# Cosine attention: compute only the upper block triangle, mirror it by PE transposes, and take the row sums from an extra matmul column

A Trainium2 kernel in raw Bass, reviewed for correctness before it was run.

## The reference

~~~python
import numpy as np
import jax
import jax.numpy as jnp
def _softmax(x, axis=-1):
    return jax.nn.softmax(x, axis=axis)
def _gelu(x):
    return jax.nn.gelu(x, approximate=True)
def _silu(x):
    return jax.nn.silu(x)
def _sigmoid(x):
    return jax.nn.sigmoid(x)
def _layernorm(x, axis=-1, eps=1e-05):
    m = jnp.mean(x, axis=axis, keepdims=True)
    v = jnp.var(x, axis=axis, keepdims=True)
    return (x - m) / jnp.sqrt(v + eps)
def _scatter_add(tgt, idx, src, axis=0):
    return tgt.at[idx].add(src)
def _segment_sum(src, seg, n):
    return jax.ops.segment_sum(src, seg, n)
kernel_name = 'mk_audio_tower_d1_tok_audfeat1024_r4_bd32a4'
def setup_inputs(seed: int=0):
    np.random.seed(seed)
    _w = jnp.asarray
    def _rec_inputs():
        import jax
        import jax.numpy as jnp
        _rk = jax.random.key(seed)
        x = -0.000212499 + 0.999965 * jax.random.normal(jax.random.fold_in(_rk, 1), (16, 375, 256), jnp.float32)
        return x
    x = _rec_inputs()
    def _L0_tok_setup():
        import jax, jax.numpy as jnp
        import numpy as np
        NUM_PATCHES = 196
        key = jax.random.key(seed)
        k1, k2, k3 = jax.random.split(key, 3)
        B, D = (128, 256)
        X = jax.random.normal(k1, (B, 1 + NUM_PATCHES, D), dtype=jnp.float32)
        W = jax.random.normal(k2, (2 * D, D), dtype=jnp.float32) * (1.0 / np.sqrt(2 * D))
        b = jax.random.normal(k3, (D,), dtype=jnp.float32) * 0.01
        return {'X': X, 'W': W, 'b': b}
    _L0_tok_all = _L0_tok_setup()
    _L0_tok_in = {k: v for k, v in _L0_tok_all.items() if k in ('W', 'b')}
    del _L0_tok_all
    def _L0_attn_setup():
        import jax, jax.numpy as jnp
        import numpy as np
        EPS = 1e-08
        key = jax.random.key(seed)
        x = jax.random.normal(key, (64, 200, 256), dtype=jnp.float32)
        return {'x': x}
    _L0_attn_all = _L0_attn_setup()
    _L0_attn_in = {k: v for k, v in _L0_attn_all.items() if k in ()}
    del _L0_attn_all
    def _L0_ffn_setup():
        import jax, jax.numpy as jnp
        import numpy as np
        B, T, C, D = (2, 1024, 256, 128)
        E = 8
        MIN_E = 2
        EPS = 1e-12
        NEG = -1000000000.0
        def _xavier(key, shape, fan_in, fan_out):
            bound = (6.0 / (fan_in + fan_out)) ** 0.5
            return jax.random.uniform(key, shape, jnp.float32, -bound, bound)
        def _forward(hidden_states, sim_matrix, gates, q_proj, k_proj, v_proj, o_proj):
            b, t, c = hidden_states.shape
            x = hidden_states.reshape(b * t, c)
            xn = x / jnp.maximum(jnp.linalg.norm(x, axis=-1, keepdims=True), EPS)
            sn = sim_matrix / jnp.maximum(jnp.linalg.norm(sim_matrix, axis=0, keepdims=True), EPS)
            logits = xn @ sn - jax.nn.sigmoid(gates)
            gated = jax.nn.relu(logits)
            mask = (gated > 0).astype(logits.dtype)
            inactive = jnp.sum(mask, axis=1) == 0
            top_idx = jax.lax.top_k(logits, MIN_E)[1]
            n = mask.shape[0]
            fb = jnp.zeros_like(mask).at[jnp.arange(n)[:, None], top_idx].set(1.0)
            mask = jnp.where(inactive[:, None] & (fb > 0), 1.0, mask)
            masked_logits = jnp.where(mask > 0, gated, NEG)
            routing_weights = jax.nn.softmax(masked_logits, axis=-1)
            m = jax.lax.stop_gradient(mask)
            q = jnp.einsum('tc,ecd,te->td', x, q_proj, m)
            k = jnp.einsum('tc,ecd,te->td', x, k_proj, m)
            v = jnp.einsum('tc,ecd,te->td', x, v_proj, m)
            qh = q.reshape(b, t, D)
            kh = k.reshape(b, t, D)
            vh = v.reshape(b, t, D)
            scores = jnp.einsum('bqd,bkd->bqk', qh, kh) / jnp.sqrt(jnp.asarray(D, qh.dtype))
            causal = jnp.tril(jnp.ones((t, t), bool))
            scores = jnp.where(causal, scores, jnp.finfo(scores.dtype).min)
            attn = jax.nn.softmax(scores, axis=-1)
            attn_out = jnp.einsum('bqk,bkd->bqd', attn, vh).reshape(b * t, D)
            final = jnp.einsum('td,edc,te->tc', attn_out, o_proj, m * routing_weights)
            return final.reshape(b, t, c)
        key = jax.random.key(seed)
        k = jax.random.split(key, 6)
        hidden_states = jax.random.normal(k[0], (B, T, C), jnp.float32)
        sim_matrix = jax.random.normal(k[1], (C, E), jnp.float32)
        gates = jnp.zeros((E,), jnp.float32)
        q_proj = _xavier(k[2], (E, C, D), C, D)
        k_proj = _xavier(k[3], (E, C, D), C, D)
        v_proj = _xavier(k[4], (E, C, D), C, D)
        o_proj = _xavier(k[5], (E, D, C), D, C)
        return dict(hidden_states=hidden_states, sim_matrix=sim_matrix, gates=gates, q_proj=q_proj, k_proj=k_proj, v_proj=v_proj, o_proj=o_proj)
    _L0_ffn_all = _L0_ffn_setup()
    _L0_ffn_in = {k: v for k, v in _L0_ffn_all.items() if k in ('sim_matrix', 'gates', 'q_proj', 'k_proj', 'v_proj', 'o_proj')}
    del _L0_ffn_all
    return {'x': x, 'L0_tok_W': _L0_tok_in['W'], 'L0_tok_b': _L0_tok_in['b'], 'L0_ffn_sim_matrix': _L0_ffn_in['sim_matrix'], 'L0_ffn_gates': _L0_ffn_in['gates'], 'L0_ffn_q_proj': _L0_ffn_in['q_proj'], 'L0_ffn_k_proj': _L0_ffn_in['k_proj'], 'L0_ffn_v_proj': _L0_ffn_in['v_proj'], 'L0_ffn_o_proj': _L0_ffn_in['o_proj']}
def reference(x, L0_tok_W, L0_tok_b, L0_ffn_sim_matrix, L0_ffn_gates, L0_ffn_q_proj, L0_ffn_k_proj, L0_ffn_v_proj, L0_ffn_o_proj):
    import jax
    import jax.numpy as jnp
    def _L0_tok_ref(X, W, b):
        import jax, jax.numpy as jnp
        import numpy as np
        NUM_PATCHES = 196
        D = X.shape[-1]
        readout = X[:, :1, :]
        other = X[:, 1:, :]
        W_other, W_read = (W[:D], W[D:])
        proj = jnp.einsum('bpd,de->bpe', other, W_other) + jnp.einsum('bod,de->boe', readout, W_read) + b
        return jax.nn.gelu(proj, approximate=False)
    def _L0_attn_ref(x):
        import jax, jax.numpy as jnp
        import numpy as np
        EPS = 1e-08
        norms = jnp.linalg.norm(x, axis=-1)
        dots = jnp.einsum('bil,bjl->bij', x, x)
        sim = dots / jnp.maximum(norms[:, :, None] * norms[:, None, :], EPS)
        atten = jax.nn.softmax(sim, axis=-1)
        out = jnp.einsum('bij,bjl->bil', atten, x) + x
        return out
    def _L0_ffn_ref(hidden_states, sim_matrix, gates, q_proj, k_proj, v_proj, o_proj):
        import jax, jax.numpy as jnp
        import numpy as np
        B, T, C, D = (2, 1024, 256, 128)
        E = 8
        MIN_E = 2
        EPS = 1e-12
        NEG = -1000000000.0
        def _xavier(key, shape, fan_in, fan_out):
            bound = (6.0 / (fan_in + fan_out)) ** 0.5
            return jax.random.uniform(key, shape, jnp.float32, -bound, bound)
        def _forward(hidden_states, sim_matrix, gates, q_proj, k_proj, v_proj, o_proj):
            b, t, c = hidden_states.shape
            x = hidden_states.reshape(b * t, c)
            xn = x / jnp.maximum(jnp.linalg.norm(x, axis=-1, keepdims=True), EPS)
            sn = sim_matrix / jnp.maximum(jnp.linalg.norm(sim_matrix, axis=0, keepdims=True), EPS)
            logits = xn @ sn - jax.nn.sigmoid(gates)
            gated = jax.nn.relu(logits)
            mask = (gated > 0).astype(logits.dtype)
            inactive = jnp.sum(mask, axis=1) == 0
            top_idx = jax.lax.top_k(logits, MIN_E)[1]
            n = mask.shape[0]
            fb = jnp.zeros_like(mask).at[jnp.arange(n)[:, None], top_idx].set(1.0)
            mask = jnp.where(inactive[:, None] & (fb > 0), 1.0, mask)
            masked_logits = jnp.where(mask > 0, gated, NEG)
            routing_weights = jax.nn.softmax(masked_logits, axis=-1)
            m = jax.lax.stop_gradient(mask)
            q = jnp.einsum('tc,ecd,te->td', x, q_proj, m)
            k = jnp.einsum('tc,ecd,te->td', x, k_proj, m)
            v = jnp.einsum('tc,ecd,te->td', x, v_proj, m)
            qh = q.reshape(b, t, D)
            kh = k.reshape(b, t, D)
            vh = v.reshape(b, t, D)
            scores = jnp.einsum('bqd,bkd->bqk', qh, kh) / jnp.sqrt(jnp.asarray(D, qh.dtype))
            causal = jnp.tril(jnp.ones((t, t), bool))
            scores = jnp.where(causal, scores, jnp.finfo(scores.dtype).min)
            attn = jax.nn.softmax(scores, axis=-1)
            attn_out = jnp.einsum('bqk,bkd->bqd', attn, vh).reshape(b * t, D)
            final = jnp.einsum('td,edc,te->tc', attn_out, o_proj, m * routing_weights)
            return final.reshape(b, t, c)
        return _forward(hidden_states, sim_matrix, gates, q_proj, k_proj, v_proj, o_proj)
    h = _L0_tok_ref(x, L0_tok_W, L0_tok_b)
    h = h + _L0_attn_ref(_layernorm(h, axis=-1))
    h = h + _L0_ffn_ref(_layernorm(h, axis=-1), L0_ffn_sim_matrix, L0_ffn_gates, L0_ffn_q_proj, L0_ffn_k_proj, L0_ffn_v_proj, L0_ffn_o_proj)
    return h
_drawn_inputs = setup_inputs
def setup_inputs(seed=0):
    import zlib
    import numpy as np
    out = dict(_drawn_inputs(seed))
    spreads = {'L0_ffn_gates': (0.0, 0.1)}
    factors = {}
    for name, (base, spread) in spreads.items():
        noise = np.random.default_rng([zlib.crc32(name.encode()), seed]).standard_normal(out[name].shape)
        drawn = base * np.exp(spread * noise) if base else spread * noise
        out[name] = jnp.asarray(drawn.astype(out[name].dtype))
    for name, factor in factors.items():
        out[name] = (out[name] * factor).astype(out[name].dtype)
    return out
~~~

## The kernel before

This version passed the check below.

Parts that the change does not touch are left out, as marked.

~~~python
import math
from contextlib import ExitStack
import concourse.bass as bass
from concourse import mybir
P = 128
ALU = mybir.AluOpType
ACT = mybir.ActivationFunctionType
F32 = mybir.dt.float32
F16 = mybir.dt.float16
AX_X = mybir.AxisListType.X
X_SCALE = 2.0 ** 6
LN_SCALE = 2.0 ** 11
W_SCALE = 2.0 ** 8
R_SCALE = 2.0 ** 4
Q_SCALE = 2.0 ** 4
P_SCALE = 2.0 ** 13
LN_EPS = 1e-5
COS_EPS = 1e-8
NORM_EPS = 1e-12
MASKED = -1e30
def audio_tower_kernel(nc, x, tok_w, tok_b, sim_matrix, gates, q_proj, k_proj, v_proj, o_proj, out):
    B, T1, C = x.shape
    T = T1 - 1
    E, _, D = q_proj.shape
    NT = -(-T // P)
    TP = NT * P
    LAST = T - (NT - 1) * P
    NC = C // P
    PAIRS = NT * E // 2
    KEYS = [min((i + 1) * P, T) for i in range(NT)]
    S_OFF = [P * i * (i + 1) // 2 for i in range(NT)]
    PT_OFF = [sum(TP - P * jj for jj in range(j)) for j in range(NT)]
    PW = S_OFF[-1] + TP
    SCORE_SCALE = 1.0 / (Q_SCALE * Q_SCALE * math.sqrt(D))
    LOG_P = math.log(P_SCALE)
    with ExitStack() as ctx:
        def sb(name, shape, dt=F32):
            return ctx.enter_context(nc.sbuf_tensor(name, shape, dt))
        def sem(name):
            return ctx.enter_context(nc.semaphore(name))
# ... lines 41 to 59 left out
            names = "abcd"[:len(dims)]
            sizes = {k: n for k, n in zip(names[1:], dims[1:])}
            return flat.rearrange(f"p ({' '.join(names)}) -> p {' '.join(names)}", **sizes)
        xin = part(region_c, 0, 2, NT, C)
        xinT = sb("xinT", [P, 2, 2, NC, TP], F16)
        stats = [sb(f"stats{n}", [P, NT, 6]) for n in (1, 2)]
        moments = [sb(f"moments{n}", [P, NT, 2]) for n in (1, 2)]
        small = [sb(f"small{n}", [P, 6, NT]) for n in (1, 2)]
        xs = [part(region_b, n * NT * C, NT, C) for n in (0, 1)]
        xhl = [sb(f"xhl{n}", [P, 2, NT, C], F16) for n in (1, 2)]
        xT = [sb(f"xT{n}", [P, 2, NC, TP], F16) for n in (1, 2)]
        rnorm_row = sb("rnorm_row", [P, TP])
        inv_norms = part(region_a, 0, NT, TP)
        cosine = part(region_a, NT * TP, NT, T)
        exp1 = part(region_a, 2 * NT * TP, NT, T)
        exp1_hl = sb("exp1_hl", [P, 2, NT, TP], F16)
        sum1 = sb("sum1", [P, NT])
        sum1_scaled = sb("sum1_scaled", [P, NT])
        inv_sum1 = sb("inv_sum1", [P, NT])
        hx_scaled = part(region_b, 2 * NT * C, NT, C)
        hx = part(region_b, 3 * NT * C, NT, C)
        logit_parts = sb("logit_parts", [P, NT, 2 * E])
        lg = sb("lg", [P, 10, NT, E])
        cmp = sb("cmp", [P, 4, NT, E * E])
        row3 = sb("row3", [P, 6, NT])
        mask16 = sb("mask16", [P, NT, E], F16)
        maskT = sb("maskT", [E, TP], F16)
# ... lines 87 to 116 left out
        RR = 32 + B
# ... lines 118 to 124 left out
        d_rnorm = nc.dram_tensor("d_rnorm", [B, TP], F32, kind="Internal").ap()
        d_mask = nc.dram_tensor("d_mask", [B, E * TP], F16, kind="Internal").ap()
        bank = [ctx.enter_context(nc.psum_tensor(f"bank{i}", [P, 512], F32)) for i in range(8)]
# ... lines 128 to 170 left out
        s_turned1_hi = sem("turned1_hi")
        s_turned1_lo = sem("turned1_lo")
        s_T1_hi = sem("T1_hi")
        s_T1_lo = sem("T1_lo")
        s_rn_stored = sem("rn_stored")
        s_rn_loaded = sem("rn_loaded")
        s_invn_ready = sem("invn_ready")
        s_dots_done = sem("dots_done")
        s_cos_ready = sem("cos_ready")
        s_exp1_full = sem("exp1_full")
        s_exp1_hi = sem("exp1_hi")
        s_exp1_lo = sem("exp1_lo")
        s_sum1_s = sem("sum1_s")
        s_sum1_i = sem("sum1_i")
        s_att_done = sem("att_done")
        s_hx_s = sem("hx_s")
        s_hx_ready = sem("hx_ready")
        s_h2_ready = sem("h2_ready")
        s_stats2 = sem("stats2")
        s_moments2 = sem("moments2")
        s_scale2 = sem("scale2")
        s_xs2 = sem("xs2")
# ... lines 193 to 249 left out
        LOADS = 2
# ... lines 251 to 263 left out
        RP = 8
# ... lines 265 to 344 left out
        def _(pool):
            g = nc.gpsimd
            g.memset(ident[:, :], 0.0).then_inc(s_setup_pool, 1)
            pool.wait_ge(s_setup_pool, 1).then_inc(s_pool_passed, 1)
            g.affine_select(out=ident[:, :], in_=ident[:, :], compare_op=ALU.not_equal, fill=1.0, base=0,
                            pattern=[[-1, P]], channel_multiplier=1).then_inc(s_setup_pool, 1)
            pool.wait_ge(s_setup_pool, 2).then_inc(s_pool_passed, 1)
            g.tensor_copy(ident16[:, :], ident[:, :]).then_inc(s_consts, 1)
            g.memset(pick32[:, :], 0.0).then_inc(s_picked, 1)
            pool.wait_ge(s_picked, 1).then_inc(s_pool_passed, 1)
            for n, first in enumerate((0, 32)):
                g.affine_select(out=pick32[:, :], in_=pick32[:, :], compare_op=ALU.not_equal,
                                fill=X_SCALE * W_SCALE / R_SCALE, base=-first, pattern=[[-1, B]],
                                channel_multiplier=1).then_inc(s_picked, 1)
                pool.wait_ge(s_picked, n + 2).then_inc(s_pool_passed, 1)
            g.tensor_copy(pick[:, :, :].rearrange("p b o -> p (b o)"), pick32[:, :]).then_inc(s_picked, 1)
            g.memset(ones[:, :], 1.0)
            g.memset(p_half[:, :], 0.5)
            g.memset(m_half[:, :], -0.5)
            g.memset(log_p[:, :], LOG_P)
            g.memset(causal[:, :], 0.0)
            for b in (qT, kT, vT, aoT):
                g.memset(b[:, :, :], 0.0)
            g.memset(exp2_hl[:, :, :], 0.0)
            g.memset(exp1_hl[:, :, :, :], 0.0)
            g.memset(lower[:, :, :], 1.0).then_inc(s_setup_pool, 1)
            pool.wait_ge(s_setup_pool, 3).then_inc(s_pool_passed, 1)
            g.affine_select(out=causal[:, TP - P:TP], in_=causal[:, TP - P:TP], compare_op=ALU.is_ge, fill=MASKED,
                            base=0, pattern=[[-1, P]], channel_multiplier=1)
            g.affine_select(out=lower[:, :, :], in_=lower[:, :, :], compare_op=ALU.is_gt, fill=0.0,
                            base=0, pattern=[[1, E], [-1, E]], channel_multiplier=0).then_inc(s_consts, 1)
            pool.wait_ge(s_setup_dve, 7).then_inc(s_pool_passed, 1)
            g.tensor_tensor(sim_norm[:, 1, :], sim_norm[:, 0, :],
                            p_half[:, 0:1].broadcast_to([P, E]), ALU.pow).then_inc(s_setup_pool, 1)
            def norm_rows(n, b, scale, floor):
                sm, v, chain = small[n], moments[n][:, :, 1], (s_pool1, s_pool2)[n]
                per = 5
                pool.wait_ge((s_moments1, s_moments2)[n], NT * (b + 1)).then_inc(s_pool_passed, 1)
                g.tensor_scalar(sm[:, 0, :], v, LN_EPS, None, ALU.add).then_inc(chain, 1)
                pool.wait_ge(chain, per * b + 1).then_inc(s_pool_passed, 1)
                g.tensor_tensor(sm[:, 1, :], sm[:, 0, :], m_half[:, :], ALU.pow).then_inc(chain, 1)
                pool.wait_ge(chain, per * b + 2).then_inc(s_pool_passed, 1)
                g.tensor_scalar(sm[:, 4, :], sm[:, 1, :], LN_SCALE, None, ALU.mult).then_inc((s_scale1, s_scale2)[n], 1)
                g.tensor_tensor(sm[:, 2, :], v, sm[:, 1, :], ALU.mult).then_inc(chain, 1)
                pool.wait_ge(chain, per * b + 3).then_inc(s_pool_passed, 1)
                g.tensor_tensor(sm[:, 3, :], sm[:, 2, :], sm[:, 1, :], ALU.mult).then_inc(chain, 1)
                pool.wait_ge(chain, per * b + 4).then_inc(s_pool_passed, 1)
                g.tensor_scalar(sm[:, 2, :], sm[:, 3, :], C * scale, floor * scale, ALU.mult, ALU.max).then_inc(chain, 1)
                pool.wait_ge(chain, per * b + 5).then_inc(s_pool_passed, 1)
                if n == 0 and later(b):
                    pool.wait_ge(s_rn_stored, 16 * b).then_inc(s_pool_passed, 1)
                    pool.wait_ge(s_invn_ready, NT * b).then_inc(s_pool_passed, 1)
                g.tensor_tensor(sm[:, 5, :], sm[:, 2, :], m_half[:, :], ALU.pow).then_inc((s_rnorm1, s_rnorm2)[n], 1)
            def low_1(b):
                pool.wait_ge(s_hi1, b + 1).then_inc(s_pool_passed, 1)
                if later(b):
                    pool.wait_ge(s_att_done, NT * b).then_inc(s_pool_passed, 1)
                g.tensor_tensor(xhl[0][:, 1, :, :], xs[0][:, :, :], xhl[0][:, 0, :, :],
                                ALU.subtract).then_inc(s_lo1, 1)
            def route_weights(b):
                at = [0]
                per = 6
                def after(ins):
                    ins.then_inc(s_weigh_pool, 1)
                    at[0] += 1
                    pool.wait_ge(s_weigh_pool, per * b + at[0]).then_inc(s_pool_passed, 1)
                mask = lg[:, 8, :, :]
                pool.wait_ge(s_mask_ready, 2 * (b + 1)).then_inc(s_pool_passed, 1)
# ... lines 413 to 423 left out
            def add_tile(n, t):
                buf, per = t % 2, 2 * NT
                pool.wait_ge(s_pair_scaled, PAIRS * n + (t + 1) * (E // 2)).then_inc(s_pool_passed, 1)
                g.tensor_tensor(prod_sum[:, 0:2, :], prod[:, buf, 0:2, :], prod[:, buf, 2:4, :],
                                ALU.add).then_inc(s_tile_summed, 1)
                pool.wait_ge(s_tile_summed, per * n + 2 * t + 1).then_inc(s_pool_passed, 1)
                g.tensor_tensor(prod_sum[:, 2, :], prod_sum[:, 0, :], prod_sum[:, 1, :], ALU.add).then_inc(s_tile_summed, 1)
                pool.wait_ge(s_tile_summed, per * n + 2 * t + 2).then_inc(s_pool_passed, 1)
                pool.wait_ge(s_pair_added, PAIRS * n + (t + 1) * (E // 2)).then_inc(s_pool_passed, 1)
                g.tensor_tensor(h[:, n, t, :], prod_sum[:, 2, :], h[:, n, t, :], ALU.add).then_inc(s_tile_ready, 1)
            def rest_of_residual(f):
                if later(f):
                    pool.wait_ge(s_h2_ready, NT * f).then_inc(s_pool_passed, 1)
                g.tensor_scalar(hx_scaled[:, :, :], xs[0][:, :, :], 1.0 / LN_SCALE, None, ALU.mult).then_inc(s_hx_s, 1)
                pool.wait_ge(s_hx_s, f + 1).then_inc(s_pool_passed, 1)
                g.tensor_tensor(hx[:, :, :], hx_scaled[:, :, :], h[:, f, :, :], ALU.add).then_inc(s_hx_ready, 1)
            def spread_norms(b):
                pool.wait_ge(s_rn_loaded, 16 * (b + 1)).then_inc(s_pool_passed, 1)
                if later(b):
                    pool.wait_ge(s_cos_ready, NT * b).then_inc(s_pool_passed, 1)
                for t in range(NT):
                    g.tensor_scalar(inv_norms[:, t, :].rearrange("p (a b) -> p a b", a=NT),
                                    rnorm_row[:, :].rearrange("p (b a) -> p a b", a=NT), small[0][:, 5, t:t + 1],
                                    1.0 / COS_EPS, ALU.mult, ALU.min).then_inc(s_invn_ready, 1)
            def low_probs(n):
                if later(n):
                    pool.wait_ge(s_pT_lo_turned, n).then_inc(s_pool_passed, 1)
                for i in range(NT):
                    pool.wait_ge(s_exp2_hi, NT * n + i + 1).then_inc(s_pool_passed, 1)
                    sl = slice(S_OFF[i], S_OFF[i] + KEYS[i])
                    done = g.tensor_tensor(exp2_hl[:, 1, sl], exp2[:, sl], exp2_hl[:, 0, sl], ALU.subtract)
                done.then_inc(s_exp2_lo, 1)
# ... lines 456 to 491 left out
        def _(act):
# ... lines 493 to 504 left out
            def split_in(b, par):
                for c in range(NC):
                    act.wait_ge(s_in_turned, NC * b + c + 1)
                    if c == 0 and (not isinstance(b, int) or b >= 2):
                        act.wait_ge(s_tok_done, b - 1)
                    a.activation(xinT[:, par, 0, c, :], bank[2 + c][:, 0:TP], ACT.Copy, scale=X_SCALE).then_inc(s_in_hi, 1)
            def gelu(b):
                act.wait_ge(s_tok_first, b + 1)
                a.activation(h[:, b, 0:NT - 1, :], bank[0][:, :].rearrange("p (t c) -> p t c", t=NT - 1), ACT.Gelu,
                             scale=1.0 / (X_SCALE * W_SCALE)).then_inc(s_h_first, 1)
                act.wait_ge(s_tok_done, b + 1)
                a.activation(h[0:LAST, b, NT - 1, :], bank[1][0:LAST, 0:C], ACT.Gelu,
                             scale=1.0 / (X_SCALE * W_SCALE)).then_inc(s_h_ready, 1)
            def slot(b, par, piece=None):
                if b is not B - 1:
                    split_in(b + 1, 1 - par)
                if piece is not None:
                    a.activation(qkv_pieces(w_qkv_hi)[:, piece, :], qkv_pieces(stage)[:, piece, :], ACT.Copy,
                                 scale=W_SCALE).then_inc(s_w_hi, 1)
                gelu(b)
            def high(n, b):
                act.wait_ge((s_xs1, s_xs2)[n], NT * (b + 1))
                if later(b):
                    act.wait_ge((s_att_done, s_turned2_hi)[n], (NT, 1)[n] * b)
                a.activation(xhl[n][:, 0, :, :], xs[n][:, :, :], ACT.Copy).then_inc((s_hi1, s_hi2)[n], 1)
            def head_high(dst, src, done, count, ready, waits, scale):
                act.wait_ge(done, count)
                for q, v in waits:
                    act.wait_ge(q, v)
                a.activation(dst[:, 0, 0:T], src[:, 0:T], ACT.Copy, scale=scale).then_inc(ready, 1)
            qkv_out = 1.0 / (LN_SCALE * W_SCALE) * Q_SCALE
            def turned_rows(f):
                act.wait_ge(s_turned1_hi, f + 1)
                if later(f):
                    act.wait_ge(s_dots_done, NT * f)
                a.activation(xT[0][:, 0, :, :].rearrange("p c t -> p (c t)"), as16(turn[0], NC * TP),
                             ACT.Copy).then_inc(s_T1_hi, 1)
                act.wait_ge(s_turned1_lo, f + 1)
                a.activation(xT[0][:, 1, :, :].rearrange("p c t -> p (c t)"), as16(turn[1], NC * TP),
                             ACT.Copy).then_inc(s_T1_lo, 1)
            def exp_cosines(f):
                for t in range(NT):
                    act.wait_ge(s_cos_ready, NT * f + t + 1)
                    if t == 0 and later(f):
                        act.wait_ge(s_exp1_lo, NT * f)
                        act.wait_ge(s_att_done, NT * f)
                        act.wait_ge(s_sum1_s, f)
                    a.activation(exp1[:, t, :], cosine[:, t, :], ACT.Exp, bias=log_p[:, :],
                                 scale=1.0 / (LN_SCALE * LN_SCALE),
                                 accum_out=sum1[:, t:t + 1]).then_inc(s_exp1_full, 1)
                    a.activation(exp1_hl[:, 0, t, 0:T], cosine[:, t, :], ACT.Exp, bias=log_p[:, :],
                                 scale=1.0 / (LN_SCALE * LN_SCALE)).then_inc(s_exp1_hi, 1)
            def turned_rows_2(f):
                act.wait_ge(s_turned2_hi, f + 1)
                if later(f):
                    act.wait_ge(s_xm_ready, E * f)
                a.activation(xT[1][:, 0, :, :].rearrange("p c t -> p (c t)"), as16(turn[0], NC * TP),
                             ACT.Copy).then_inc(s_T2_hi, 1)
            def turned_mask(f):
                act.wait_ge(s_mask_turned, f + 1)
                if later(f):
                    act.wait_ge(s_mask_stored, 16 * f)
                a.activation(maskT[:, :], as16(turn[1], TP)[0:E, :], ACT.Copy).then_inc(s_mask_row, 1)
            def route_exp(f):
                act.wait_ge(s_weigh_pool, 6 * f + 4)
                a.activation(lg[:, 7, :, :], lg[:, 6, :, :], ACT.Exp).then_inc(s_route_exp, 1)
            def negate_max(n):
                act.wait_ge(s_scores_out, NT * (n + 1))
                a.activation(neg_max[:, :], row_max[:, :], ACT.Identity, bias=log_p[:, :],
                             scale=-SCORE_SCALE).then_inc(s_negmax_ready, 1)
            def exp_scores(n, i):
                if i == 0:
# ... lines 577 to 693 left out
        def _(dve):
# ... lines 695 to 712 left out
            dve.wait_ge(s_read_loaded, 32)
            v.tensor_tensor(read_row[:, :], bank[4][0:RR, 0:C], read_bias[:, :], ALU.add).then_inc(s_setup_dve, 1)
            dve.wait_ge(s_setup_dve, 4)
            v.tensor_scalar(read_hl[:, :], read_row[:, :], R_SCALE, None, ALU.mult).then_inc(s_setup_dve, 1)
# ... lines 717 to 728 left out
                    dve.wait_ge(s_w_hi, piece + 1)
                    v.scalar_tensor_tensor(qkv_pieces(w_qkv_lo)[:, piece, :], qkv_pieces(stage)[:, piece, :], W_SCALE,
                                           qkv_pieces(w_qkv_hi)[:, piece, :], ALU.mult, ALU.subtract).then_inc(s_w_lo, 1)
            def output_weights_low(k):
                sl = slice(k * (E * C // 2), (k + 1) * (E * C // 2))
                dve.wait_ge(s_w_hi, 3 * NC + k + 1)
                v.scalar_tensor_tensor(w_o[:, 1, sl], stage_o[:, k, :], W_SCALE, w_o[:, 0, sl],
                                       ALU.mult, ALU.subtract).then_inc(s_w_lo, 1)
            def router_directions():
                dve.wait_ge(s_setup_pool, 4)
                v.tensor_scalar(sim_norm[:, 2, :], sim_norm[:, 1, :], NORM_EPS, 1.0 / LN_SCALE, ALU.max,
                                ALU.mult).then_inc(s_setup_dve, 1)
                dve.wait_ge(s_setup_dve, 8)
                v.reciprocal(sim_norm[:, 3, :], sim_norm[:, 2, :]).then_inc(s_routed_dve, 1)
                dve.wait_ge(s_routed_dve, 1)
                v.tensor_tensor(stage_sim[:, 3, :, :], stage_sim[:, 0, :, :],
                                sim_norm[:, 3, :].unsqueeze(1).broadcast_to([P, NC, E]), ALU.mult).then_inc(s_setup_dve, 1)
            def router_low():
                dve.wait_ge(s_sim_hi, 1)
                v.tensor_tensor(w_sim[:, :, 1, :], stage_sim[:, 3, :, :], w_sim[:, :, 0, :],
                                ALU.subtract).then_inc(s_sim_lo, 1)
                dve.wait_ge(s_gate_exp, 1)
                v.tensor_scalar(gate_tmp[:, 2, :], gate_tmp[:, 1, :], 1.0, None, ALU.add).then_inc(s_setup_dve, 1)
                dve.wait_ge(s_setup_dve, 10)
                v.reciprocal(sig[:, :], gate_tmp[:, 2, :]).then_inc(s_setup_dve, 1)
            def norm_sums(n, b, t):
                v.bn_stats(stats[n][:, t, :], h[:, b, t, :]).then_inc((s_stats1, s_stats2)[n], 1)
            def norm_stats(n, b, sums=True):
                st, mo = (s_stats1, s_stats2)[n], (s_moments1, s_moments2)[n]
                for t in range(NT):
# ... lines 759 to 784 left out
            def route(b):
# ... lines 786 to 790 left out
                L, M = lg[:, 2, :, :], lg[:, 3, :, :]
# ... lines 792 to 820 left out
                if later(b):
                    dve.wait_ge(s_mask_turned, b)
                v.tensor_tensor(mask16[:, :, :], lg[:, 0, :, :], M, ALU.add).then_inc(s_mask_ready, 1)
                v.tensor_tensor(lg[:, 8, :, :], lg[:, 0, :, :], M, ALU.add).then_inc(s_mask_ready, 1)
                assert at[0] == RP
            def mask_tokens(b, e):
# ... lines 827 to 831 left out
                    dve.wait_ge(s_v_done, E * (b - 1) + e + 1)
                v.tensor_tensor(xm[:, e, :, 0:T], xT[1][:, :, :, 0:T].rearrange("p a c t -> p (a c) t"),
                                mask_all[:, e, 0:T].unsqueeze(1).broadcast_to([P, 2 * NC, T]),
                                ALU.mult).then_inc(s_xm_ready, 1)
            def cosines(f, t):
                dve.wait_ge(s_invn_ready, NT * f + t + 1)
                dve.wait_ge(s_dots_done, NT * f + t + 1)
                if t == 0 and later(f):
                    dve.wait_ge(s_exp1_hi, NT * f)
                v.tensor_tensor(cosine[:, t, :], work[t % 2][:, 0:T], inv_norms[:, t, 0:T],
                                ALU.mult).then_inc(s_cos_ready, 1)
            def exp_low(f, t):
                dve.wait_ge(s_exp1_hi, NT * f + t + 1)
                if t == 0 and later(f):
                    dve.wait_ge(s_att_done, NT * f)
                v.tensor_tensor(exp1_hl[:, 1, t, 0:T], exp1[:, t, :], exp1_hl[:, 0, t, 0:T],
                                ALU.subtract).then_inc(s_exp1_lo, 1)
            def scale_sums(f):
                dve.wait_ge(s_exp1_full, NT * (f + 1))
                v.tensor_scalar(sum1_scaled[:, :], sum1[:, :], LN_SCALE, None, ALU.mult).then_inc(s_sum1_s, 1)
            def residual(f):
                dve.wait_ge(s_sum1_s, f + 1)
                v.reciprocal(inv_sum1[:, :], sum1_scaled[:, :]).then_inc(s_sum1_i, 1)
                dve.wait_ge(s_sum1_i, f + 1).then_inc(s_dve_passed, 1)
                dve.wait_ge(s_hx_ready, f + 1).then_inc(s_dve_passed, 1)
                for t in range(NT):
                    dve.wait_ge(s_att_done, NT * f + t + 1)
                    v.scalar_tensor_tensor(h[:, f, t, :], att_bank[t][:, 0:C], inv_sum1[:, t:t + 1],
                                           hx[:, t, :], ALU.mult, ALU.add).then_inc(s_h2_ready, 1)
                    if t == 1:
                        dve.wait_ge(s_h2_ready, NT * f + 1).then_inc(s_dve_passed, 1)
                        norm_sums(1, f, 0)
                for t in (1, 2):
                    dve.wait_ge(s_h2_ready, NT * f + t + 1).then_inc(s_dve_passed, 1)
                    norm_sums(1, f, t)
                norm_stats(1, f, sums=False)
            def low_2(f):
                dve.wait_ge(s_hi2, f + 1)
                if later(f):
                    dve.wait_ge(s_turned2_lo, f)
                v.tensor_tensor(xhl[1][:, 1, :, :], xs[1][:, :, :], xhl[1][:, 0, :, :],
                                ALU.subtract).then_inc(s_lo2, 1)
            def turned_low_2(f):
                dve.wait_ge(s_turned2_lo, f + 1)
                v.tensor_copy(xT[1][:, 1, :, :].rearrange("p c t -> p (c t)"),
                              as16(turn[1], NC * TP)).then_inc(s_T2_lo, 1)
            def weight_max(f):
                dve.wait_ge(s_weigh_pool, 6 * f + 3)
                v.tensor_reduce(row3[:, 2, :], lg[:, 9, :, :], AX_X, ALU.max).then_inc(s_weigh_dve, 1)
            def weight_sum(f):
                dve.wait_ge(s_route_exp, f + 1)
                v.tensor_reduce(row3[:, 3, :], lg[:, 7, :, :], AX_X, ALU.add).then_inc(s_weigh_dve, 1)
                dve.wait_ge(s_weigh_dve, 3 * f + 2)
                v.reciprocal(row3[:, 4, :], row3[:, 3, :]).then_inc(s_weigh_dve, 1)
            def mask_scores(n, i, src):
                dve.wait_ge(s_scores_done, NT * n + i + 1).then_inc(s_dve_passed, 1)
                if i == 0 and later(n):
                    dve.wait_ge(s_exp2_hi, NT * n).then_inc(s_dve_passed, 1)
                    dve.wait_ge(s_negmax_ready, n).then_inc(s_dve_passed, 1)
                v.tensor_tensor_reduce(scores[:, S_OFF[i]:S_OFF[i] + KEYS[i]], src[:, 0:KEYS[i]],
                                       causal[:, TP - P - i * P:TP - P - i * P + KEYS[i]], 1.0, -3e38,
                                       ALU.add, ALU.max, row_max[:, i:i + 1]).then_inc(s_scores_out, 1)
            def turned_probs_low(n):
                dve.wait_ge(s_pT_lo_turned, n + 1)
                if final(n):
                    dve.wait_ge(s_pv_done, n)
                v.tensor_copy(pT[:, 1, :], as16(turn[0], PW)).then_inc(s_pT_lo, 1)
            def step(i, g1, f, m, n):
                def pairs(a, b):
                    if n is not None:
                        for p in range(a, b):
                            add_pair(n, p)
                def F(fn, *a):
                    if f is not None:
                        fn(f, *a)
                for t in range(NT):
                    if not early(m) and not (t == 0 and second(m)):
                        F(cosines, t)
                if not early(m):
                    F(exp_low, 0)
                if n is not None:
                    for i in range(NT) if not final(n) else ():
                        if i == NT - 1:
                            F(exp_low, 1)
                            F(exp_low, 2)
                        mask_scores(n, i, out_bank[i % 2])
                elif f is not None and not early(m):
                    exp_low(f, 1)
                    exp_low(f, 2)
                if not early(m):
                    F(scale_sums)
                if g1 is not None:
                    norm_stats(0, g1)
                if n is not None:
                    dve.wait_ge(s_v_turned, n + 1)
                    if later(n):
                        dve.wait_ge(s_pv_done, n)
                    v.tensor_copy(v_tok[:, :, :, :].rearrange("p a t d -> p (a t d)"),
                                  as16(bank[4] if final(n) else turn[0], 2 * NT * D)).then_inc(s_v_tok_ready, 1)
                F(residual)
                if n is not None and not final(n):
# ... lines 933 to 940 left out
                if n is not None:
                    dve.wait_ge(s_sum2_s, n + 1)
                    v.reciprocal(inv_sum2[:, :], sum2_scaled[:, :]).then_inc(s_sum2_i, 1)
                    dve.wait_ge(s_sum2_i, n + 1)
                    v.tensor_tensor(out_w[:, :, :], route_w[:, n, :, :],
# ... lines 946 to 994 left out
            slot(7, 1, 2 * NC)
            for t in range(NT):
                cosines(0, t)
            dve.wait_ge(s_h_ready, 2)
            norm_stats(0, 1)
            slot(8, 0, 2 * NC + 1)
            router_low()
            for t in range(NT):
                exp_low(0, t)
            scale_sums(0)
            slot(9, 1)
            norm_apply(0, 1)
            residual(0)
            slot(10, 0)
            norm_apply(1, 0)
            slot(11, 1)
            low_2(0)
            turned_low_2(0)
            dve.wait_ge(s_consts, 2)
# ... lines 1014 to 1018 left out
            weight_max(0)
            slot(14, 0)
            for e in range(E):
                mask_tokens(0, e)
                if e == 1:
                    cosines(1, 2)
                if e == 5:
                    for t in range(NT):
                        exp_low(1, t)
                    scale_sums(1)
            weight_sum(0)
            dve.wait_ge(s_h_ready, B)
            pipeline(dve, step)
        @block.tensor
        def _(pe):
            t_ = nc.tensor
            def turn_in(b, par):
                pe.wait_ge(s_x_loaded1 if par else s_x_loaded0, 16 * LOADS * (b // 2 + 1) if isinstance(b, int)
                           else (b + (2 - par)) * (8 * LOADS))
                for c in range(NC):
                    if later(b):
                        pe.wait_ge(s_in_lo, NC * (b - 1) + c + 1)
                    for t in range(NT):
                        last = t_.transpose(bank[2 + c][:, t * P:(t + 1) * P], xin[:, par, t, c * P:(c + 1) * P], ident[:, :])
                    last.then_inc(s_in_turned, 1)
            def project(b, par):
                pe.wait_ge(s_in_lo, NC * (b + 1))
# ... lines 1046 to 1119 left out
            def dots(f, t, m=None):
                if t == 1 and m is not None and later(m):
                    pe.wait_ge(s_v_lo, m)
                if t == 0:
                    pe.wait_ge(s_T1_hi, f + 1)
                    pe.wait_ge(s_T1_lo, f + 1)
                    if later(f):
                        pe.wait_ge(s_h2_ready, NT * f)
                if t == 2:
                    pe.wait_ge(s_cos_ready, NT * f + 1)
                for c in range(NC):
                    split_product(work[t % 2][:, 0:T], [xT[0][:, p, c, t * P:(t + 1) * P] for p in range(2)],
                                  [xT[0][:, p, c, 0:T] for p in range(2)], c == 0, c == NC - 1,
                                  s_dots_done if c == NC - 1 else None)
            def attend(f, t):
                if t == 0:
                    pe.wait_ge(s_exp1_lo, NT * (f + 1))
                    pe.wait_ge(s_cos_ready, NT * (f + 1))
                for j in range(NT):
                    split_product(att_bank[t][:, 0:C], [exp1_hl[:, p, j, t * P:(t + 1) * P] for p in range(2)],
                                  [xhl[0][:, p, j, :] for p in range(2)], j == 0, j == NT - 1,
                                  s_att_done if j == NT - 1 else None)
            def logits(f):
                pe.wait_ge(s_T2_hi, f + 1)
                pe.wait_ge(s_T2_lo, f + 1)
                for t in range(NT):
                    dst = turn[0][:, t * 2 * E:(t + 1) * 2 * E]
                    for c in range(NC):
                        t_.matmul(dst, xT[1][:, 0, c, t * P:(t + 1) * P], w_sim[:, c, :, :].rearrange("p a e -> p (a e)"),
                                  start=(c == 0), stop=False, skip_group_check=True)
                    for c in range(NC):
                        last = t_.matmul(dst[:, 0:E], xT[1][:, 1, c, t * P:(t + 1) * P], w_sim[:, c, 0, :],
                                         start=False, stop=(c == NC - 1), skip_group_check=True)
                last.then_inc(s_logits_done, 1)
            def turn_mask(f):
                pe.wait_ge(s_mask_ready, 2 * (f + 1))
                pe.wait_ge(s_T2_lo, f + 1)
                for t in range(NT):
                    last = t_.transpose(as16(turn[1], TP)[0:E, t * P:(t + 1) * P], mask16[:, t, :], ident16[:, :])
                last.then_inc(s_mask_turned, 1)
            def score(n, i):
                if i == 0:
# ... lines 1162 to 1220 left out
            def step(i, g1, f, m, n):
                def F(fn, *a):
                    if f is not None:
                        fn(f, *a)
                def M(*us):
                    if m is not None:
                        for u in us:
                            unit(m, u // E, u % E)
                def N(fn, *a):
                    if n is not None:
                        fn(n, *a)
                if early(m):
                    M(*range(5))
                    for t in range(NT):
                        attend(f, t)
                    M(*range(5, 12))
                    pe.wait_ge(s_hi2, f + 1)
                    turn_rows(1, f, 0, turn[0], s_turned2_hi)
                    M(12)
                    pe.wait_ge(s_lo2, f + 1)
                    turn_rows(1, f, 1, turn[1], s_turned2_lo)
                    M(13)
# ... lines 1243 to 1249 left out
                M(0)
                F(dots, 0)
                F(dots, 1, m)
                M(*(1, 2, 3) if second(m) else (1,))
                F(dots, 2)
                if not final(n):
                    N(score, 0)
                    N(score, 1)
                if not second(m):
                    M(2, 3)
                if not final(n):
                    N(score, 2)
                if f is not None:
                    pe.wait_ge(s_T1_hi, f + 1)
                elif n == B - 2:
                    pe.wait_ge(s_logits_out, B)
                    pe.wait_ge(s_mask_row, B)
                N(turn_v)
                M(4)
# ... lines 1269 to 1271 left out
                if n is not None and f is not None:
                    pe.wait_ge(s_h2_ready, NT * (f + 1))
                if f is None:
                    M(6, 7)
# ... lines 1276 to 1318 left out
            slot(1, 1)
            slot(2, 0)
            looped_slots(pe, slot)
            turn_first(0)
            slot(7, 1)
            for t in range(NT):
                dots(0, t)
            slot(8, 0)
            slot(9, 1)
            for t in range(NT):
                attend(0, t)
            slot(10, 0)
            slot(11, 1)
            turn_first(1)
            pe.wait_ge(s_hi2, 1)
            pe.wait_ge(s_T1_hi, 2)
            turn_rows(1, 0, 0, turn[0], s_turned2_hi)
            pe.wait_ge(s_lo2, 1)
            pe.wait_ge(s_T1_lo, 2)
# ... lines 1338 to 1351 left out
_INS = ['x', 'L0_tok_W', 'L0_tok_b', 'L0_ffn_sim_matrix', 'L0_ffn_gates', 'L0_ffn_q_proj', 'L0_ffn_k_proj',
        'L0_ffn_v_proj', 'L0_ffn_o_proj']
def kernel(**inputs):
# ... lines 1355 to 1360 left out
    for name in _INS:
        a = _np.ascontiguousarray(inputs[name])
        arrays[f"in_{name}_dram"] = a
        args.append(nc.dram_tensor(f"in_{name}_dram", a.shape, _mybir.dt.from_np(a.dtype), kind="ExternalInput").ap())
    B, T1, C = inputs['x'].shape
    args.append(nc.dram_tensor("out_0_dram", (B, T1 - 1, C), _mybir.dt.from_np(_np.dtype('float32')),
# ... lines 1367 to 1371 left out
~~~

## The change

The cosine matrix is symmetric, so the kernel now computes dots, cosines and exponentials only for column blocks at or right of the diagonal. The three missing blocks (high and low halves) are transposed on the tensor engine into `turn[1]` and copied back into `exp1_hl` by the vector engine. The softmax denominator no longer comes from `accum_out`. A constant `LN_SCALE` column appended to `xhl[0]`, zero on the padding rows, makes the attention matmul deliver the scaled row sum in column C.

~~~diff
--- before.py
+++ after.py
@@ -65,17 +65,16 @@
         stats = [sb(f"stats{n}", [P, NT, 6]) for n in (1, 2)]
         moments = [sb(f"moments{n}", [P, NT, 2]) for n in (1, 2)]
         small = [sb(f"small{n}", [P, 6, NT]) for n in (1, 2)]
         xs = [part(region_b, n * NT * C, NT, C) for n in (0, 1)]
-        xhl = [sb(f"xhl{n}", [P, 2, NT, C], F16) for n in (1, 2)]
+        xhl = [sb(f"xhl{n}", [P, 2, NT, C + 2 * (2 - n)], F16) for n in (1, 2)]
+        sum_column = sb("sum_column", [P, NT])
         xT = [sb(f"xT{n}", [P, 2, NC, TP], F16) for n in (1, 2)]
         rnorm_row = sb("rnorm_row", [P, TP])
         inv_norms = part(region_a, 0, NT, TP)
         cosine = part(region_a, NT * TP, NT, T)
         exp1 = part(region_a, 2 * NT * TP, NT, T)
         exp1_hl = sb("exp1_hl", [P, 2, NT, TP], F16)
-        sum1 = sb("sum1", [P, NT])
-        sum1_scaled = sb("sum1_scaled", [P, NT])
         inv_sum1 = sb("inv_sum1", [P, NT])
         hx_scaled = part(region_b, 2 * NT * C, NT, C)
         hx = part(region_b, 3 * NT * C, NT, C)
         logit_parts = sb("logit_parts", [P, NT, 2 * E])
@@ -176,12 +175,12 @@
         s_rn_loaded = sem("rn_loaded")
         s_invn_ready = sem("invn_ready")
         s_dots_done = sem("dots_done")
         s_cos_ready = sem("cos_ready")
-        s_exp1_full = sem("exp1_full")
         s_exp1_hi = sem("exp1_hi")
         s_exp1_lo = sem("exp1_lo")
-        s_sum1_s = sem("sum1_s")
+        s_exp1_turned = sem("exp1_turned")
+        s_exp1_square = sem("exp1_square")
         s_sum1_i = sem("sum1_i")
         s_att_done = sem("att_done")
         s_hx_s = sem("hx_s")
         s_hx_ready = sem("hx_ready")
@@ -366,12 +365,17 @@
             for b in (qT, kT, vT, aoT):
                 g.memset(b[:, :, :], 0.0)
             g.memset(exp2_hl[:, :, :], 0.0)
             g.memset(exp1_hl[:, :, :, :], 0.0)
+            g.memset(sum_column[:, :], LN_SCALE)
             g.memset(lower[:, :, :], 1.0).then_inc(s_setup_pool, 1)
             pool.wait_ge(s_setup_pool, 3).then_inc(s_pool_passed, 1)
             g.affine_select(out=causal[:, TP - P:TP], in_=causal[:, TP - P:TP], compare_op=ALU.is_ge, fill=MASKED,
                             base=0, pattern=[[-1, P]], channel_multiplier=1)
+            g.affine_select(out=sum_column[:, NT - 1:NT], in_=sum_column[:, NT - 1:NT], compare_op=ALU.is_ge,
+                            fill=0.0, base=LAST - 1, pattern=[[0, 1]], channel_multiplier=-1).then_inc(s_setup_pool, 1)
+            pool.wait_ge(s_setup_pool, 4).then_inc(s_pool_passed, 1)
+            g.tensor_copy(xhl[0][:, 0, :, C:C + 1], sum_column[:, :].unsqueeze(2))
             g.affine_select(out=lower[:, :, :], in_=lower[:, :, :], compare_op=ALU.is_gt, fill=0.0,
                             base=0, pattern=[[1, E], [-1, E]], channel_multiplier=0).then_inc(s_consts, 1)
             pool.wait_ge(s_setup_dve, 7).then_inc(s_pool_passed, 1)
             g.tensor_tensor(sim_norm[:, 1, :], sim_norm[:, 0, :],
@@ -398,9 +402,9 @@
             def low_1(b):
                 pool.wait_ge(s_hi1, b + 1).then_inc(s_pool_passed, 1)
                 if later(b):
                     pool.wait_ge(s_att_done, NT * b).then_inc(s_pool_passed, 1)
-                g.tensor_tensor(xhl[0][:, 1, :, :], xs[0][:, :, :], xhl[0][:, 0, :, :],
+                g.tensor_tensor(xhl[0][:, 1, :, 0:C], xs[0][:, :, :], xhl[0][:, 0, :, 0:C],
                                 ALU.subtract).then_inc(s_lo1, 1)
             def route_weights(b):
                 at = [0]
                 per = 6
@@ -441,10 +445,10 @@
                 pool.wait_ge(s_rn_loaded, 16 * (b + 1)).then_inc(s_pool_passed, 1)
                 if later(b):
                     pool.wait_ge(s_cos_ready, NT * b).then_inc(s_pool_passed, 1)
                 for t in range(NT):
-                    g.tensor_scalar(inv_norms[:, t, :].rearrange("p (a b) -> p a b", a=NT),
-                                    rnorm_row[:, :].rearrange("p (b a) -> p a b", a=NT), small[0][:, 5, t:t + 1],
+                    g.tensor_scalar(inv_norms[:, t, t * P:TP].rearrange("p (a b) -> p a b", a=NT - t),
+                                    rnorm_row[:, :].rearrange("p (b a) -> p a b", a=NT)[:, t:NT, :], small[0][:, 5, t:t + 1],
                                     1.0 / COS_EPS, ALU.mult, ALU.min).then_inc(s_invn_ready, 1)
             def low_probs(n):
                 if later(n):
                     pool.wait_ge(s_pT_lo_turned, n).then_inc(s_pool_passed, 1)
@@ -525,9 +529,9 @@
             def high(n, b):
                 act.wait_ge((s_xs1, s_xs2)[n], NT * (b + 1))
                 if later(b):
                     act.wait_ge((s_att_done, s_turned2_hi)[n], (NT, 1)[n] * b)
-                a.activation(xhl[n][:, 0, :, :], xs[n][:, :, :], ACT.Copy).then_inc((s_hi1, s_hi2)[n], 1)
+                a.activation(xhl[n][:, 0, :, 0:C], xs[n][:, :, :], ACT.Copy).then_inc((s_hi1, s_hi2)[n], 1)
             def head_high(dst, src, done, count, ready, waits, scale):
                 act.wait_ge(done, count)
                 for q, v in waits:
                     act.wait_ge(q, v)
@@ -547,13 +551,11 @@
                     act.wait_ge(s_cos_ready, NT * f + t + 1)
                     if t == 0 and later(f):
                         act.wait_ge(s_exp1_lo, NT * f)
                         act.wait_ge(s_att_done, NT * f)
-                        act.wait_ge(s_sum1_s, f)
-                    a.activation(exp1[:, t, :], cosine[:, t, :], ACT.Exp, bias=log_p[:, :],
-                                 scale=1.0 / (LN_SCALE * LN_SCALE),
-                                 accum_out=sum1[:, t:t + 1]).then_inc(s_exp1_full, 1)
-                    a.activation(exp1_hl[:, 0, t, 0:T], cosine[:, t, :], ACT.Exp, bias=log_p[:, :],
+                    a.activation(exp1[:, t, t * P:T], cosine[:, t, t * P:T], ACT.Exp, bias=log_p[:, :],
+                                 scale=1.0 / (LN_SCALE * LN_SCALE))
+                    a.activation(exp1_hl[:, 0, t, t * P:T], cosine[:, t, t * P:T], ACT.Exp, bias=log_p[:, :],
                                  scale=1.0 / (LN_SCALE * LN_SCALE)).then_inc(s_exp1_hi, 1)
             def turned_rows_2(f):
                 act.wait_ge(s_turned2_hi, f + 1)
                 if later(f):
@@ -734,9 +736,9 @@
                 dve.wait_ge(s_w_hi, 3 * NC + k + 1)
                 v.scalar_tensor_tensor(w_o[:, 1, sl], stage_o[:, k, :], W_SCALE, w_o[:, 0, sl],
                                        ALU.mult, ALU.subtract).then_inc(s_w_lo, 1)
             def router_directions():
-                dve.wait_ge(s_setup_pool, 4)
+                dve.wait_ge(s_setup_pool, 5)
                 v.tensor_scalar(sim_norm[:, 2, :], sim_norm[:, 1, :], NORM_EPS, 1.0 / LN_SCALE, ALU.max,
                                 ALU.mult).then_inc(s_setup_dve, 1)
                 dve.wait_ge(s_setup_dve, 8)
                 v.reciprocal(sim_norm[:, 3, :], sim_norm[:, 2, :]).then_inc(s_routed_dve, 1)
@@ -837,28 +839,31 @@
                 dve.wait_ge(s_invn_ready, NT * f + t + 1)
                 dve.wait_ge(s_dots_done, NT * f + t + 1)
                 if t == 0 and later(f):
                     dve.wait_ge(s_exp1_hi, NT * f)
-                v.tensor_tensor(cosine[:, t, :], work[t % 2][:, 0:T], inv_norms[:, t, 0:T],
+                v.tensor_tensor(cosine[:, t, t * P:T], work[t % 2][:, t * P:T], inv_norms[:, t, t * P:T],
                                 ALU.mult).then_inc(s_cos_ready, 1)
             def exp_low(f, t):
                 dve.wait_ge(s_exp1_hi, NT * f + t + 1)
                 if t == 0 and later(f):
                     dve.wait_ge(s_att_done, NT * f)
-                v.tensor_tensor(exp1_hl[:, 1, t, 0:T], exp1[:, t, :], exp1_hl[:, 0, t, 0:T],
+                v.tensor_tensor(exp1_hl[:, 1, t, t * P:T], exp1[:, t, t * P:T], exp1_hl[:, 0, t, t * P:T],
                                 ALU.subtract).then_inc(s_exp1_lo, 1)
-            def scale_sums(f):
-                dve.wait_ge(s_exp1_full, NT * (f + 1))
-                v.tensor_scalar(sum1_scaled[:, :], sum1[:, :], LN_SCALE, None, ALU.mult).then_inc(s_sum1_s, 1)
+            def exp_lower(f):
+                dve.wait_ge(s_exp1_turned, f + 1)
+                turned = as16(turn[1], NC * TP).rearrange("p (a w) -> p a w", a=2)
+                for j in range(1, NT):
+                    at = sum(range(1, j)) * P
+                    v.tensor_copy(exp1_hl[:, :, j, 0:j * P], turned[:, :, at:at + j * P]).then_inc(s_exp1_square, 1)
             def residual(f):
-                dve.wait_ge(s_sum1_s, f + 1)
-                v.reciprocal(inv_sum1[:, :], sum1_scaled[:, :]).then_inc(s_sum1_i, 1)
-                dve.wait_ge(s_sum1_i, f + 1).then_inc(s_dve_passed, 1)
                 dve.wait_ge(s_hx_ready, f + 1).then_inc(s_dve_passed, 1)
                 for t in range(NT):
+                    rows = P if t < NT - 1 else LAST
                     dve.wait_ge(s_att_done, NT * f + t + 1)
-                    v.scalar_tensor_tensor(h[:, f, t, :], att_bank[t][:, 0:C], inv_sum1[:, t:t + 1],
-                                           hx[:, t, :], ALU.mult, ALU.add).then_inc(s_h2_ready, 1)
+                    v.reciprocal(inv_sum1[0:rows, t:t + 1], att_bank[t][0:rows, C:C + 1]).then_inc(s_sum1_i, 1)
+                    dve.wait_ge(s_sum1_i, NT * f + t + 1)
+                    v.scalar_tensor_tensor(h[0:rows, f, t, :], att_bank[t][0:rows, 0:C], inv_sum1[0:rows, t:t + 1],
+                                           hx[0:rows, t, :], ALU.mult, ALU.add).then_inc(s_h2_ready, 1)
                     if t == 1:
                         dve.wait_ge(s_h2_ready, NT * f + 1).then_inc(s_dve_passed, 1)
                         norm_sums(1, f, 0)
                 for t in (1, 2):
@@ -908,19 +913,18 @@
                     if not early(m) and not (t == 0 and second(m)):
                         F(cosines, t)
                 if not early(m):
                     F(exp_low, 0)
+                    F(exp_low, 1)
                 if n is not None:
                     for i in range(NT) if not final(n) else ():
                         if i == NT - 1:
-                            F(exp_low, 1)
                             F(exp_low, 2)
+                            F(exp_lower)
                         mask_scores(n, i, out_bank[i % 2])
                 elif f is not None and not early(m):
-                    exp_low(f, 1)
                     exp_low(f, 2)
-                if not early(m):
-                    F(scale_sums)
+                    exp_lower(f)
                 if g1 is not None:
                     norm_stats(0, g1)
                 if n is not None:
                     dve.wait_ge(s_v_turned, n + 1)
@@ -1000,9 +1004,9 @@
             slot(8, 0, 2 * NC + 1)
             router_low()
             for t in range(NT):
                 exp_low(0, t)
-            scale_sums(0)
+            exp_lower(0)
             slot(9, 1)
             norm_apply(0, 1)
             residual(0)
             slot(10, 0)
@@ -1024,9 +1028,9 @@
                     cosines(1, 2)
                 if e == 5:
                     for t in range(NT):
                         exp_low(1, t)
-                    scale_sums(1)
+                    exp_lower(1)
             weight_sum(0)
             dve.wait_ge(s_h_ready, B)
             pipeline(dve, step)
         @block.tensor
@@ -1127,19 +1131,32 @@
                         pe.wait_ge(s_h2_ready, NT * f)
                 if t == 2:
                     pe.wait_ge(s_cos_ready, NT * f + 1)
                 for c in range(NC):
-                    split_product(work[t % 2][:, 0:T], [xT[0][:, p, c, t * P:(t + 1) * P] for p in range(2)],
-                                  [xT[0][:, p, c, 0:T] for p in range(2)], c == 0, c == NC - 1,
+                    split_product(work[t % 2][:, t * P:T], [xT[0][:, p, c, t * P:(t + 1) * P] for p in range(2)],
+                                  [xT[0][:, p, c, t * P:T] for p in range(2)], c == 0, c == NC - 1,
                                   s_dots_done if c == NC - 1 else None)
+            def turn_exp(f):
+                pe.wait_ge(s_exp1_lo, NT * f + NT - 1)
+                k = 0
+                for p in range(2):
+                    for j in range(1, NT):
+                        for i in range(j):
+                            last = t_.transpose(as16(turn[1], NC * TP)[:, k * P:(k + 1) * P],
+                                                exp1_hl[:, p, i, j * P:(j + 1) * P], ident16[:, :])
+                            k += 1
+                last.then_inc(s_exp1_turned, 1)
             def attend(f, t):
                 if t == 0:
                     pe.wait_ge(s_exp1_lo, NT * (f + 1))
+                    pe.wait_ge(s_exp1_square, (NT - 1) * (f + 1))
                     pe.wait_ge(s_cos_ready, NT * (f + 1))
                 for j in range(NT):
-                    split_product(att_bank[t][:, 0:C], [exp1_hl[:, p, j, t * P:(t + 1) * P] for p in range(2)],
-                                  [xhl[0][:, p, j, :] for p in range(2)], j == 0, j == NT - 1,
-                                  s_att_done if j == NT - 1 else None)
+                    for k, (ep, xp, n) in enumerate(((0, 0, C + 1), (0, 1, C), (1, 0, C + 1))):
+                        last = t_.matmul(att_bank[t][:, 0:n], exp1_hl[:, ep, j, t * P:(t + 1) * P],
+                                         xhl[0][:, xp, j, 0:n], start=(j == 0 and k == 0),
+                                         stop=(j == NT - 1 and k == 2), skip_group_check=True)
+                last.then_inc(s_att_done, 1)
             def logits(f):
                 pe.wait_ge(s_T2_hi, f + 1)
                 pe.wait_ge(s_T2_lo, f + 1)
                 for t in range(NT):
@@ -1229,8 +1246,9 @@
                 def N(fn, *a):
                     if n is not None:
                         fn(n, *a)
                 if early(m):
+                    turn_exp(f)
                     M(*range(5))
                     for t in range(NT):
                         attend(f, t)
                     M(*range(5, 12))
@@ -1255,9 +1273,12 @@
                 if not final(n):
                     N(score, 0)
                     N(score, 1)
                 if not second(m):
-                    M(2, 3)
+                    M(2)
+                F(turn_exp)
+                if not second(m):
+                    M(3)
                 if not final(n):
                     N(score, 2)
                 if f is not None:
                     pe.wait_ge(s_T1_hi, f + 1)
@@ -1324,8 +1345,9 @@
             for t in range(NT):
                 dots(0, t)
             slot(8, 0)
             slot(9, 1)
+            turn_exp(0)
             for t in range(NT):
                 attend(0, t)
             slot(10, 0)
             slot(11, 1)
~~~

## The check

The check is the build for the chip, then a run in the instruction-level simulator with its race detector on. The run must end, and the outputs must be finite and agree with the reference within bounds. The ways it can end:

A. it passes
B. a data race: two accesses to the same memory (SBUF, PSUM or DRAM) that nothing orders, a PSUM bank conflict among them
C. a semaphore race: a wait that different increments can meet, or an increment or clear that is not ordered with a wait and can change what the wait sees
D. deadlock or hang: instructions wait on each other for ever, whether the build finds the cycle, the simulator stops, or the run times out
E. NaN or inf turns up in an output or on the way
F. wrong values: finite, but they differ from the reference by more than the check allows
G. a read of memory that was never written or still holds another tile's data, or an access out of bounds
H. the build refuses the kernel: no space, an operand or instruction that the hardware rules do not allow, or a check of the builder such as low-precision accumulation
I. the chip stops the program with an error

## The review, before the run

Sizes: T=374, NT=3, TP=384, LAST=118, C=256, NC=2.

**`turn[1]` (least trusted).** `turn_exp` adds a writer to a bank already used by `turn_rows` and `turn_mask`.
- Earlier readers: `dots(f, 0)` waits `s_T1_lo` at f+1, so ACT has drained the turned rows. ACT's read of the turned mask of f-1 precedes the mask store and load, `mask_tokens(f-1, ·)` and so `M(0)`.
- For f=1, `turn_exp` runs before any `M`. However, `s_exp1_lo` reaches 5 only after `mask_tokens(0, 5)` on the in-order DVE, which gives the same chain.
- Later writers: `attend` waits `s_exp1_square` at `(NT - 1) * (f + 1)`, and later `turn_rows` follow it. This also covers `att_bank[2]` sharing the bank.
- Between the two stand only `M(3)`, `score`, `turn_v` (into `turn[0]`) and `M(4)`. The bank map itself is not shown.

**Deadlock.** `exp_lower` makes DVE wait for PE.
- Prologue f=0: PE runs `slot(9, 1)` before `turn_exp(0)`, while DVE runs `exp_lower(0)` before its own `slot(9, 1)`. `project(9)` and `turn_in(10)` need `s_in_lo` up to 20, the low halves of item 9. DVE has no `slot(15)`, so its `slot(b)` must prepare b+1. Item 9 therefore comes from `slot(8)`, and there is no cycle.
- f=1: `exp_lower(1)` holds back `mask_tokens(0, 6)`. PE calls `turn_exp(1)` before `M(*range(5))`, so there is no cycle.
- Steady state: PE needs `exp_low` 0 and 1 before `turn_exp`, and DVE now issues both before `mask_scores`. `score(n, 2)` needs only `mask_scores(n, 0)`, which precedes `exp_lower`.

**Counts.** `s_exp1_turned` rises 1 per f, `s_exp1_square` 2 and `s_sum1_i` 3; the waits match. `turn_exp` waits 3f+2, enough because it reads only row tiles 0 and 1. `s_setup_pool` gains one increment and `router_directions` moves from 4 to 5. A hidden waiter on 4 would be wrong, but the fourth increment fed only the router norm.

**Layout.** Transposed blocks come in order (1,0), (2,0), (2,1) per half: 6·128 = 768 fp16 = `NC * TP`. `at` is 0 for j=1 and 128 for j=2, which matches. The bank holds 1024 fp16. `inv_norms[:, t, t * P:TP]` splits into NT-t blocks of 128 and takes the matching slice of `rnorm_row`.

**Padding and uninitialised reads.** Columns 374–383 of `exp1_hl` keep their memset zeros, so the mirrored padding rows are zero. In diagonal block (2,2) the padding rows hold exp values, but the sum column is zero there (`base=LAST - 1`, multiplier -1 keeps p ≤ 117). Padding queries have sum 0; the reciprocal covers only `0:rows`, so no inf arises. Padding rows of `h` keep their earlier contents, which the first layer norm already read. `xhl[0]` element C+1 and the low half's column C are never read.

**Column C ordering.** Pool writes it after waiting `s_setup_pool` 4. PE reaches it through later Pool work (`s_invn_ready`), DVE and `s_exp1_lo`. ACT's `high` now writes only `0:C`.

**exp1 / exp1_hl reuse.** `exp_low` waits `s_exp1_hi`, which follows the exp1 activation on ACT, as before. `exp_low` at t=0 and ACT both wait `s_att_done` before overwriting; `exp_lower` follows on DVE. PE's transposes precede `attend`, so that count covers them too.

**PSUM group.** The first matmul starts with 257 columns. The high-high and low-high products both include the sum column; the high-low one has 256. That gives (hi+lo)·2048 once per key. 257 fp32 fit the 512-column bank. The Trainium skill's PSUM page limits a DVE instruction to one PSUM tensor input; `residual` reads the reciprocal from SBUF.

**Numerics.** 2048 is exact in fp16, exp peaks near 22268, and sums stay near 1.7e10 in fp32. The cosine is symmetric up to accumulation order.

**Space.** Semaphore count is unchanged; SBUF grows by tens of bytes at most.

Chances: A 86%, B 4%, C 1%, D 3%, E 1%, F 2%, G 1%, H 2%, I 0%.
Forecast: A.

## The result

The version passed the check.

## Why

The run ended with finite outputs inside the bounds and no race report. It does not say which edge did the work, so what follows is read from the code.

**Reuse of `turn[1]`.**
- `turn_exp` writes 6 blocks of 128 fp16, which is 768 = `NC * TP`. `exp_lower` reads them after `dve.wait_ge(s_exp1_turned, f + 1)`.
- Before the write, `dots` has waited `pe.wait_ge(s_T1_lo, f + 1)`, so ACT has emptied the turned rows of the same trip.
- After it, `attend` waits `pe.wait_ge(s_exp1_square, (NT - 1) * (f + 1))`: two copies per trip, so 2, 4, 6. Later `turn_rows` and `turn_mask` calls stand behind that wait in PE order.
- A writer of this bank placed between `turn_exp` and `attend`, with nothing that orders it after the copies, would have raced with them. The bank map, the body of `unit` and the steady-state `attend` calls are left out, so this step rests partly on the run.

**Block order.** The transposes go (j=1,i=0), (2,0), (2,1) for each half. `at` is 0 and 128, with widths 128 and 256. With the `i` and `j` loops exchanged, the order would start with i=0 for j=1 and 2, then i=1 for j=2. At NT=3 that is the same order, so this slip would only show with more tiles.

**The new DVE-to-PE wait.** In the prologue DVE calls `exp_lower(1)` at `e == 5`, before `mask_tokens(0, 6)`. In PE's early branch `turn_exp(f)` stands before `M(*range(5))`. Placed after the `attend` calls of that branch, it would leave PE stopped in `attend` at the wait on `s_exp1_square`, while DVE stood in `exp_lower` at the wait on `s_exp1_turned` (not run).

**Early wait value.** `pe.wait_ge(s_exp1_lo, NT * f + NT - 1)` covers row tiles 0 and 1 only. `exp1_hl[:, p, i, ...]` with `i < j` reads no other tile.

**The sum column.**
- `sum_column` is 2048, and 0 on partitions 118 to 127 of the last tile. In the diagonal block (2,2) those key rows hold exponentials. Without the `affine_select`, ten extra terms would enter the denominator of queries 256 to 373.
- The mirrored blocks need no such help, because their padding rows come from columns 374 to 383, still zero from the memset.
- `(0, 1, C)` keeps the low half's column C, which no shown line writes, out of the product. `C + 1` there would have read memory that no shown line writes.

**The reciprocal.** Padding queries have a zero sum. `inv_sum1[0:rows, t:t + 1]` with `LAST` for the last tile keeps 1/0 away. `dve.wait_ge(s_sum1_i, NT * f + t + 1)` separates the write of the [P, 1] operand from its use. The Trainium skill's page "VectorE: DVE Perf Modes" reports such a read measured as stale, for a reduce result used by the very next instruction with no semaphore between them.

**Overwriting `exp1_hl`.** `exp_low` at t=0 and ACT wait `s_att_done` at `NT * f`. `exp_lower` follows on DVE, and the transposes precede `attend` on PE.

**Counts.** `s_setup_pool` gains its fourth increment from `sum_column`, and `router_directions` now waits for 5. Left at 4, it could have read `sim_norm[:, 1, :]` before Pool wrote it.

The evidence does not settle the size of the error, the gain in time, or which hidden lines add further order.

## On a chip

The pass leaves open whether the timing there exposes an order the simulator did not. The fp16 transposes use even blocks at word-aligned starts, read from the code, and no chip run is shown.

## The review in hindsight

The forecast was right. The step that decided it was tracing both directions of the new handshake: PE waits for `exp_low`, DVE waits for `turn_exp`, and PE waits again for `s_exp1_square`, each placed in code order for f=0, f=1 and the steady state.

The padding work was also sound. It followed the ten padding rows separately through the diagonal block, the mirrored blocks, the sum column and the reciprocal.

Two flaws are real but small. "This also covers `att_bank[2]` sharing the bank" states a sharing that no printed line shows, just before the review says that the bank map is not shown. The list of work between the transposes and `attend` gives the steady state only; in the early branch it is `M(*range(5))`.

## What to carry to other kernels

When a kernel computes half of a symmetric matrix and mirrors it, follow the padding rows and columns through each block kind separately, since mirrored blocks and diagonal blocks may hold different things there. When a new step makes two engines wait for each other, write down both code orders for the first trip, the second and the steady state. A per-partition scalar that one Vector instruction writes and the next one uses needs a wait between them.
